# Schedule of the xx input loads for the paired chunks and for the closing chunk pair

A Trainium2 kernel in Tile, reviewed for correctness before it was run.

## The reference

~~~python
import numpy as np
import jax
import jax.numpy as jnp
def _softmax(x, axis=-1):
    return jax.nn.softmax(x, axis=axis)
def _gelu(x):
    return jax.nn.gelu(x, approximate=True)
def _silu(x):
    return jax.nn.silu(x)
def _sigmoid(x):
    return jax.nn.sigmoid(x)
def _layernorm(x, axis=-1, eps=1e-5):
    m = jnp.mean(x, axis=axis, keepdims=True)
    v = jnp.var(x, axis=axis, keepdims=True)
    return (x - m) / jnp.sqrt(v + eps)
def _scatter_add(tgt, idx, src, axis=0):
    return tgt.at[idx].add(src)
def _segment_sum(src, seg, n):
    return jax.ops.segment_sum(src, seg, n)
kernel_name = 'mk_rec_standalone_d1_rec_5a0562'
def setup_inputs(seed: int = 0):
    np.random.seed(seed)
    _w = jnp.asarray
    def _rec_inputs():
        import jax
        import jax.numpy as jnp
        _rk = jax.random.key(seed)
        r_x = -0.000520686 + 1.00062 * jax.random.normal(jax.random.fold_in(_rk, 1), (1024, 64, 16), jnp.float32)
        return r_x
    r_x = _rec_inputs()
    def _L0_rec_setup():
        import jax, jax.numpy as jnp
        import numpy as np
        B, F, E = (2048, 64, 16)
        CROSS = [128, 128, 128]
        def _cin_forward(x, Ws, bs, fc_w, fc_b, split_half=True):
            x0 = x
            h = x
            xs = []
            n = len(Ws)
            for i in range(n):
                z = jnp.einsum('bfe,bge->bfge', x0, h)
                Bn, f0, fh, e = z.shape
                z = z.reshape(Bn, f0 * fh, e)
                y = jnp.einsum('oc,bce->boe', Ws[i], z) + bs[i][None, :, None]
                if split_half and i != n - 1:
                    half = y.shape[1] // 2
                    x_i, h = (y[:, :half, :], y[:, half:, :])
                else:
                    x_i, h = (y, y)
                xs.append(x_i)
            pooled = jnp.sum(jnp.concatenate(xs, axis=1), axis=2)
            return pooled @ fc_w.T + fc_b
        key = jax.random.key(seed)
        ks = jax.random.split(key, 16)
        x = jax.random.normal(ks[0], (B, F, E), dtype=jnp.float32)
        prev = F
        ws, bs = ([], [])
        fc_in = 0
        for i, out_ch in enumerate(CROSS):
            in_ch = F * prev
            s = 1.0 / np.sqrt(in_ch)
            ws.append(jax.random.uniform(ks[1 + 2 * i], (out_ch, in_ch), jnp.float32, -s, s))
            bs.append(jax.random.uniform(ks[2 + 2 * i], (out_ch,), jnp.float32, -s, s))
            if i != len(CROSS) - 1:
                out_ch //= 2
            prev = out_ch
            fc_in += prev
        sfc = 1.0 / np.sqrt(fc_in)
        fc_w = jax.random.uniform(ks[10], (1, fc_in), jnp.float32, -sfc, sfc)
        fc_b = jax.random.uniform(ks[11], (1,), jnp.float32, -sfc, sfc)
        return {'x': x, 'W0': ws[0], 'b0': bs[0], 'W1': ws[1], 'b1': bs[1], 'W2': ws[2], 'b2': bs[2], 'fc_w': fc_w, 'fc_b': fc_b}
    _L0_rec_all = _L0_rec_setup()
    _L0_rec_in = {k: v for k, v in _L0_rec_all.items() if k in ('W0', 'b0', 'W1', 'b1', 'W2', 'b2', 'fc_w', 'fc_b', )}
    del _L0_rec_all
    return {
        "r_x": r_x,
        "L0_rec_W0": _L0_rec_in["W0"],
        "L0_rec_b0": _L0_rec_in["b0"],
        "L0_rec_W1": _L0_rec_in["W1"],
        "L0_rec_b1": _L0_rec_in["b1"],
        "L0_rec_W2": _L0_rec_in["W2"],
        "L0_rec_b2": _L0_rec_in["b2"],
        "L0_rec_fc_w": _L0_rec_in["fc_w"],
        "L0_rec_fc_b": _L0_rec_in["fc_b"],
    }
def reference(r_x, L0_rec_W0, L0_rec_b0, L0_rec_W1, L0_rec_b1, L0_rec_W2, L0_rec_b2, L0_rec_fc_w, L0_rec_fc_b):
    import jax
    import jax.numpy as jnp
    def _L0_rec_ref(x, W0, b0, W1, b1, W2, b2, fc_w, fc_b):
        import jax, jax.numpy as jnp
        import numpy as np
        B, F, E = (2048, 64, 16)
        CROSS = [128, 128, 128]
        def _cin_forward(x, Ws, bs, fc_w, fc_b, split_half=True):
            x0 = x
            h = x
            xs = []
            n = len(Ws)
            for i in range(n):
                z = jnp.einsum('bfe,bge->bfge', x0, h)
                Bn, f0, fh, e = z.shape
                z = z.reshape(Bn, f0 * fh, e)
                y = jnp.einsum('oc,bce->boe', Ws[i], z) + bs[i][None, :, None]
                if split_half and i != n - 1:
                    half = y.shape[1] // 2
                    x_i, h = (y[:, :half, :], y[:, half:, :])
                else:
                    x_i, h = (y, y)
                xs.append(x_i)
            pooled = jnp.sum(jnp.concatenate(xs, axis=1), axis=2)
            return pooled @ fc_w.T + fc_b
        return _cin_forward(x, [W0, W1, W2], [b0, b1, b2], fc_w, fc_b)
    y = _L0_rec_ref(r_x, L0_rec_W0, L0_rec_b0, L0_rec_W1, L0_rec_b1, L0_rec_W2, L0_rec_b2, L0_rec_fc_w, L0_rec_fc_b)
    return y
~~~

## The kernel before

This version deadlocked:

~~~text
DeadlockException: Deadlock detected!
Tile xx_1_796 (needed by I-797, InstDMACopy from kernel.py::109) is waiting for a slot of tag 'xx' of pool 'sp' (bufs=2); all of that tag's slots are held by xx_3_641, xx_4_766.
If the tiles on a line above must be live at the same time, raise bufs= for their tag or give some of them another tag.
  line 809, in kernel: with tile.TileContext(nc) as tc:
~~~

~~~python
from contextlib import ExitStack
import concourse.bass as bass
import concourse.tile as tile
from concourse import mybir
from concourse._compat import with_exitstack
F32 = mybir.dt.float32
AF = mybir.ActivationFunctionType
ALU = mybir.AluOpType
AX = mybir.AxisListType
F = 64
E = 16
B = 1024
CB = 32
N = CB * E
H2 = N // 2
CUT = 24
NCH = B // CB
NI = 4
NJ = 4
NT = NI * NJ
XR = 128 + NI
EXT = 96
HEAD = [2, 3, 0, 1]
NF = len(HEAD)
KEPT = HEAD[-2:]
NV = 200
SQ = slice(96, 128)
QS = 16.0
NZ = 14
SPAN = 31
NPAIR = NCH // 2 - 4
GROUPS = [(j, i) for j in range(2) for i in range(NI) if (j, i) != (1, 0)]
@with_exitstack
def cin_kernel(ctx, tc, xra, xrb, wh, w0r, w1h, w2t, wx1, wx0, vec, out):
    nc = tc.nc
    ctx.enter_context(tc.manual_schedule())
    const = ctx.enter_context(tc.tile_pool(name="const", bufs=1))
    xp = ctx.enter_context(tc.tile_pool(name="xp", bufs=3))
    sp = ctx.enter_context(tc.tile_pool(name="sp", bufs=2))
    ps = ctx.enter_context(tc.tile_pool(name="ps", bufs=2, space=bass.MemoryType.PSUM))
    dr = ctx.enter_context(tc.tile_pool(name="dr", bufs=1, space=bass.MemoryType.DRAM))
    halves = [slice(0, F), slice(F, 128)]
    def const_tile(name, shape):
        return const.tile(shape, F32, tag=name, name=name)
    blocks = [const_tile(f"z{n}", [128, NI, N]) for n in range(NZ)]
    vacant, left = list(range(NZ)), {}
    def take(uses=1):
        n = vacant.pop(0)
        left[n] = uses
        return n
    def used(n, times=1):
        left[n] -= times
        assert left[n] >= 0
        if left[n] == 0:
            vacant.append(n)
    def flat(n):
        return blocks[n].rearrange("p i n -> p (i n)")
    vs = const_tile("vs", [128, NV])
    nc.scalar.dma_start(out=vs, in_=vec)
    fc2, bh1, bh2 = vs[:, 0:1], vs[:, 1:2], vs[0:64, 2:3]
    bcol, fcol, fcb = vs[:, 3:5], vs[:, 5:7], vs[:, 7:8]
    w0ds, fcr = vs[:, 8:72], vs[:, 72:200]
    fv2 = const_tile("fv2", [128, 32])
    nc.scalar.activation(fv2, fc2.to_broadcast([128, 32]), AF.Identity, scale=QS)
    misc = ps.tile([128, N], F32, tag="acc", name="misc", bufs=4)
    zeros = nc.const_aps.tensor(0.0, [128, 128])
    for n in (128,) * 6 + (64,):
        nc.tensor.matmul(misc[:, 0:n], zeros, zeros[:, 0:n], start=True, stop=True)
    shift = const_tile("shift", [128, 96])
    nc.gpsimd.memset(shift, 0.0)
    for base in (0, 64, -64):
        nc.gpsimd.affine_select(
            out=shift, in_=shift, compare_op=ALU.not_equal, fill=1.0, base=base,
            pattern=[[-1, 96]], channel_multiplier=1,
        )
    ones = const_tile("ones", [128, 2])
    nc.gpsimd.memset(ones, 0.0)
    nc.gpsimd.memset(ones[0:64, 0:1], 1.0)
    nc.gpsimd.memset(ones[64:128, 1:2], 1.0)
    w_all = const_tile("w_all", [128, NT, 128])
    ws = const_tile("ws", [128, 5, 2 * NI, F])
    va, vb, v0 = (const_tile(n, [128, F]) for n in ("va", "vb", "v0"))
    res = const_tile("res", [128, 128])
    snaps = [const_tile(f"snap{n}", [128, N]) for n in range(4)]
    uu = const_tile("uu", [128, 2, N])
    xas, xbs, xxs, es = {}, {}, {}, {}
    def load_xa(c, at=slice(0, NI)):
        if c not in xas or at.start == 0:
            xas[c] = xp.tile([128, NI, N], F32, tag="xa", name=f"xa_{c}")
        nc.sync.dma_start(
            out=xas[c][:, at, :],
            in_=bass.AP(
                tensor=xra.tensor, offset=c * XR * N + at.start * N,
                ap=[[N, 128], [1, (at.stop - at.start) * N]],
            ),
        )
    def quarter(c, j):
        xbs.setdefault(c, {})[j] = xp.tile([128, N], F32, tag="xb", name=f"xb_{c}_{j}", bufs=9)
        return xbs[c][j]
    def load_xb(c, *js):
        for j in js or range(NJ):
            nc.sync.dma_start(out=quarter(c, j), in_=xrb[c, :, j, :])
    def load_e(c):
        es[c] = sp.tile([128, N], F32, tag="e", name=f"e_{c}", bufs=4)
        nc.sync.dma_start(out=es[c], in_=xra[c, 0:128])
    def load_xx(k):
        xxs[k] = sp.tile([128, N], F32, tag="xx", name=f"xx_{k}")
        for n in range(2):
            nc.sync.dma_start(out=xxs[k][halves[n]], in_=xra[2 * k + n, 0:F])
    def square(c):
        nc.scalar.activation(es[c][halves[1]], es[c][halves[1]], AF.Square)
    def load_chunk(c):
        load_xa(c)
        load_xb(c)
    c0, c1, c2, c3 = HEAD
    w0b = take()
    w0t = blocks[w0b]
    w2b = [take(), take()]
    w2s = [flat(n) for n in w2b]
    w1b = take()
    w1s = flat(w1b)
    load_xa(c0, slice(0, 1))
    nc.sync.dma_start(out=w0t[:, 0, :], in_=wh)
    load_xa(c0, slice(1, 2))
    load_xa(c0, slice(2, 4))
    load_xa(c1, slice(0, 1))
    nc.sync.dma_start(out=w0t[:, 1:NJ, :], in_=w0r)
    load_xa(c1, slice(1, 4))
    w0s = [w0t[:, j, :].rearrange("p (i v g) -> p i v g", v=2, g=F) for j in range(NJ)]
    xb_gps = [quarter("gps", n) for n in range(2)]
    for k in range(2):
        nc.sync.dma_start(out=w2s[k], in_=w2t[k])
    nc.sync.dma_start(out=w1s, in_=w1h)
    load_xa(c2)
    load_xb(c2)
    def shifted(c, j, tag):
        xbs.setdefault(c, {})[j] = ps.tile(
            [128, N], F32, tag=tag, name=f"xp_{c}_{j}", bufs=4 if tag == "acc" else 2
        )
    def shift_pair(c, js):
        for r, j in enumerate(js):
            for h in range(2):
                at = 4 * (j + 1) + 16 * h
                nc.tensor.matmul(
                    xbs[c][j][halves[h]], shift[halves[r], at : at + F],
                    xas[c][halves[r], 0, :], start=True, stop=True,
                )
    for j, tag in enumerate(("y", "y", "set", "acc")):
        shifted(c0, j, tag)
    shift_pair(c0, (0, 1))
    shift_pair(c0, (2, 3))
    acc = const_tile("acc", [128, 2, NCH // 2, CB])
    hb = const_tile("hb", [128, NF // 2, N])
    accs, zs, ys, parts = {}, {}, {}, {}
    def new_acc(c, n=N, tag="acc"):
        if c == NCH - 1:
            parts[c] = [
                (ps.tile([128, cols.stop - cols.start], F32, tag=tag, name=f"acc_{c}_{n}", bufs=bufs), cols)
                for n, (tag, bufs, cols) in enumerate(
                    (("acc", 4, slice(0, E * CUT)), ("set", 2, slice(E * CUT, N)))
                )
            ]
            return
        accs[c] = ps.tile([128, n], F32, tag=tag, name=f"acc_{c}", bufs=4 if tag == "acc" else 2)
    def product(c, j, first=0, last=NI, engine=nc.vector, uses=1):
        if first == 0:
            zs[c, j] = take(uses)
        at = slice(first, last)
        engine.tensor_tensor(
            blocks[zs[c, j]][:, at, :], xas[c][:, at, :],
            xbs[c][j].unsqueeze(1).to_broadcast([128, last - first, N]), ALU.mult,
        )
    def pieces(c):
        return parts[c] if c in parts else [(accs[c], slice(0, N))]
    def half_contract(c, *js, last=None):
        for j in js:
            for i in range(NI):
                t = j * NI + i
                for n in range(2):
                    nc.tensor.matmul(
                        accs[c][halves[n]], w_all[:, t, 0:64],
                        blocks[zs[c, j]][:, i, n * H2 : (n + 1) * H2],
                        start=(t == 0), stop=(j == last and i == NI - 1),
                    )
            used(zs[c, j])
    def keep_h1(c):
        for n in range(2):
            nc.scalar.activation(
                hb[halves[c % 2], c // 2, n * H2 : (n + 1) * H2], accs[c][halves[n]],
                AF.Identity, bias=bh1[halves[n]],
            )
    def head_q_tile(k, j, i):
        t = j * NI + i
        for c in (2 * k, 2 * k + 1):
            nc.tensor.matmul(
                accs[c][halves[1 - c % 2]], w_all[:, t, 64:128], blocks[zs[c, j]][:, i, :],
                start=(t == 0), stop=False, skip_group_check=True,
            )
            used(zs[c, j])
    def factors(c, snap=3, which=slice(0, 1)):
        h = halves[c % 2]
        for acc_c, cols in pieces(c)[which]:
            q = snaps[snap][h, cols]
            nc.scalar.activation(
                q, acc_c[64 - h.start : 128 - h.start], AF.Identity, scale=1.0 / QS
            )
            if c in HEAD:
                hc = hb[h, c // 2, :]
                nc.vector.tensor_tensor(hc, acc_c[h], hc, ALU.add)
                nc.vector.tensor_tensor(uu[h, 0, :], hc, q, ALU.mult)
                continue
            nc.vector.scalar_tensor_tensor(
                uu[h, 0, cols], acc_c[h], bh1[h], q, ALU.add, ALU.mult
            )
    def x_v0x(k):
        nc.vector.scalar_tensor_tensor(uu[:, 1, :], ys[k], cx, xxs[k], ALU.add, ALU.mult)
    def sums(k, rows=slice(0, 128), of=slice(0, 2), half=slice(0, CB)):
        nc.vector.tensor_reduce(
            acc[rows, of, k, half],
            uu[rows, of, E * half.start : E * half.stop].rearrange("p k (b e) -> p k b e", e=E),
            AX.X,
            ALU.add,
        )
    def h1_weights(j, other=None):
        nc.vector.tensor_tensor(
            w_all[:, j * NI : (j + 1) * NI, 0:64], w0s[j][:, :, 0, :],
            w0s[j][:, :, 1, :] if other is None else other, ALU.add,
        )
    new_acc(c0, H2)
    w0p = ps.tile([128, 2, NI, F], F32, tag="set", name="w0p")
    w0q = misc.rearrange("p (j i g) -> p j i g", i=NI, g=F)
    w0o = [w0p[:, 0], w0p[:, 1], w0q[:, 0], w0q[:, 1]]
    nc.scalar.copy(w0o[0], w0s[0][:, :, 1, :])
    h1_weights(0, w0o[0])
    nc.scalar.copy(xb_gps[0], xbs[c0][1])
    xbs[c0][1] = xb_gps[0]
    for i in ((0, 2), (2, 3), (3, 4)):
        product(c0, 1, *i, engine=nc.gpsimd)
    product(c0, 0, 0, 1)
    product(c0, 0, 1, 2)
    product(c0, 0, 2, NI)
    nc.scalar.copy(w0o[1], w0s[1][:, :, 1, :])
    product(c0, 2, 0, 2)
    h1_weights(1, w0o[1])
    product(c0, 2, 2, NI)
    for j in (2, 3):
        nc.scalar.copy(w0o[j], w0s[j][:, :, 1, :])
    for j in (2, 3):
        h1_weights(j, w0o[j])
    used(w0b)
    half_contract(c0, 0)
    for j, tag in ((0, "y"), (3, "acc"), (1, "y"), (2, "set")):
        shifted(c1, j, tag)
    shift_pair(c1, (0, 3))
    half_contract(c0, 1)
    shift_pair(c1, (1, 2))
    new_acc(c1, H2)
    nc.scalar.copy(xb_gps[1], xbs[c1][3])
    xbs[c1][3] = xb_gps[1]
    product(c0, 3)
    load_chunk(c3)
    half_contract(c0, 2, 3, last=3)
    keep_h1(c0)
    for j in range(NJ - 1):
        product(c1, j)
    product(c1, NJ - 1, engine=nc.gpsimd)
    v2b = take()
    v2r = flat(v2b)[:, 0:1024].rearrange("p (n c) -> p n c", n=2)
    v2t = res[:, 0:F]
    for n in range(2):
        pv = ps.tile([128, 512], F32, tag=("set", "y")[n], name=f"pv2_{n}")
        for k in range(4):
            nc.tensor.matmul(
                pv[32 * k : 32 * k + 32], fv2, w2s[n][:, k * 512 : (k + 1) * 512],
                start=True, stop=True,
                tile_position=(0, 32 * k),
            )
        nc.vector.transpose(v2r[:, n, :], pv)
        used(w2b[n])
    v2q = v2r.rearrange("p n (s r) -> p (n s) r", r=32)[:, :, 0]
    for h in range(2):
        at = slice(32 * h, 32 * h + 32)
        nc.vector.tensor_copy(v2t[halves[h], at], v2q[halves[h]])
        nc.scalar.copy(v2t[halves[1 - h], at], v2q[halves[h]])
    used(v2b)
    half_contract(c1, 0, 3, 1)
    mb = take()
    m_sb = blocks[mb]
    pms = [
        ps.tile([128, N], F32, tag=tag, name=f"pm_{m}", bufs=4 if tag == "acc" else 2)
        for m, tag in enumerate(("acc", "set", "y", "y"))
    ]
    for m in (0, 1):
        for n in range(2):
            for h in range(2):
                nc.tensor.matmul(
                    pms[m + 2 * n][halves[h ^ n]], v2t[halves[h]],
                    w1s[halves[h], (m + 2 * n) * N : (m + 2 * n + 1) * N], start=True, stop=True,
                )
    used(w1b)
    cx = const_tile("cx", [128, 1])
    pcx = ps.tile([128, 1], F32, tag="acc", name="pcx", bufs=4)
    for to in halves:
        nc.tensor.matmul(pcx[to], v2t[0:64], bh2, start=True, stop=True)
    xb2 = ps.tile([128, N], F32, tag="set", name=f"xp_{c2}_{NJ - 1}")
    nc.scalar.copy(xb2, xbs[c2][NJ - 1])
    xbs[c2][NJ - 1] = xb2
    for m in (0, 2, 1, 3):
        nc.scalar.copy(m_sb[:, m, :], pms[m])
    half_contract(c1, 2, last=2)
    md = dr.tile([EXT, EXT, F], F32, tag="md", name="md")
    row = EXT * F
    def m_ap(f1, f2, dims):
        return bass.AP(tensor=md.tensor, offset=md.offset + f1 * row + f2 * F, ap=dims)
    m_rows = m_sb.rearrange("p m c -> p (m c)")
    for half, queue in enumerate((nc.sync, nc.scalar)):
        queue.dma_start(
            out=m_ap(0, 32 * half, [[row, F], [1, 32 * F]]), in_=m_rows[halves[half]]
        )
    nc.sync.dma_start(out=m_ap(64, 32, [[row, 32], [1, 32 * F]]), in_=m_rows[64:96])
    nc.sync.dma_start(out=m_ap(32, 64, [[row, 32], [1, 32 * F]]), in_=m_rows[32:64])
    nc.sync.dma_start(out=m_ap(64, 64, [[row, 32], [1, 4 * F]]), in_=m_rows[0:32, 0 : 4 * F])
    nc.sync.dma_start(
        out=m_ap(64, 68, [[row, 4], [4 * F, 7], [1, 4 * F]]),
        in_=m_rows[0:4, 4 * F :].rearrange("p (k c) -> p k c", c=4 * F),
    )
    used(mb)
    for j in (0, 1):
        xb3 = ps.tile([128, N], F32, tag="y", name=f"xp_{c3}_{j}")
        nc.scalar.copy(xb3, xbs[c3][j])
        xbs[c3][j] = xb3
    nc.scalar.activation(cx, pcx, AF.Identity, scale=1.0 / QS)
    keep_h1(c1)
    new_acc(c2, H2)
    for j in range(NJ):
        product(c2, j, uses=1 + NI)
    product(c3, NJ - 1, engine=nc.gpsimd, uses=1 + NI)
    nc.gpsimd.tensor_tensor(
        ws[:, 0], w_all[:, 8:16, 0:64], w_all[:, 0:8, 0:64], ALU.subtract
    )
    half_contract(c2, *range(NJ), last=3)
    msb = take()
    ms = flat(msb).rearrange("p (v t g) -> p v t g", v=2, g=F)
    def skewed(f1, f2, dims):
        at = len(dims) - 2
        return m_ap(f1, f2, dims[:at] + [[row + F, F]] + dims[at:])
    queues = (nc.sync, nc.scalar)
    def read_columns(j, queue, half):
        queue.dma_start(
            out=ms[halves[half], 1, j * NI : (j + 1) * NI],
            in_=skewed(0, 16 * half + 4 * (j + 1), [[row, NI], [1, F]]),
        )
    def read_rows(js, queue, half):
        queue.dma_start(
            out=ms[halves[half], 0].rearrange("p (j i) g -> p j (i g)", i=NI)[:, js],
            in_=skewed(
                16 * half + 4 * (js.start + 1), 0, [[4 * row, js.stop - js.start], [1, NI * F]]
            ),
        )
    for half, queue in enumerate(queues):
        read_rows(slice(0, 1), queue, half)
        read_columns(0, queue, half)
        read_rows(slice(1, NJ), queue, half)
    new_acc(c3, H2)
    for j in range(NJ - 1):
        product(c3, j, uses=1 + NI)
    keep_h1(c2)
    half_contract(c3, 0, 3, 1, 2, last=2)
    for j in range(1, NJ):
        for half in range(2):
            read_columns(j, nc.scalar if half and j == 2 else nc.sync, half)
    nc.sync.dma_start(out=va[halves[1]], in_=m_ap(0, 0, [[row + F, F], [1, F]]))
    def q_weights(j):
        at = slice(j * NI, (j + 1) * NI)
        nc.vector.tensor_tensor(w_all[:, at, 64:128], ms[:, 0, at], ms[:, 1, at], ALU.add)
    keep_h1(c3)
    for j in range(NJ):
        q_weights(j)
    used(msb)
    nc.vector.memset(w_all[SQ, (NJ - 1) * NI, 64:128], 0.0)
    load_chunk(4)
    for n in (4, 5, 0, 1):
        load_e(n)
    for c in KEPT:
        new_acc(c, tag="set")
    for t in range(NT):
        head_q_tile(0, t // NI, t % NI)
    nc.gpsimd.tensor_tensor(ws[:, 2], w_all[:, 0:8, 0:64], w_all[:, 0:8, 64:128], ALU.subtract)
    nc.gpsimd.tensor_tensor(ws[:, 1], ws[:, 0], w_all[:, 0:8, 64:128], ALU.add)
    nc.gpsimd.tensor_tensor(ws[:, 3], w_all[:, 8:16, 64:128], ws[:, 1], ALU.subtract)
    nc.gpsimd.tensor_tensor(vb[halves[1]], va[halves[1]], w0ds[halves[1]], ALU.subtract)
    nc.scalar.activation(ws[:, 4], w_all[:, 8:16, 0:64], AF.Identity, scale=-1.0)
    nc.scalar.activation(ws[:, 4, NI], ws[:, 2, NI], AF.Identity, scale=-1.0)
    cst = const_tile("cst", [128, 1])
    csl = const_tile("csl", [128, 1])
    nc.gpsimd.memset(acc[64:128, 0, NCH // 2 - 1, CUT:], 0.0)
    ops = []
    def at(when, fn, *args, **flags):
        ops.append((when, len(ops), fn, args, flags))
    def zipped(when, *columns):
        for n, column in enumerate(columns):
            for m, (fn, *args) in enumerate(column):
                at(when + m + n / len(columns), fn, *args)
    def mm(out, w, rhs, start=False, stop=False):
        nc.tensor.matmul(out, w, rhs, start=start, stop=stop, skip_group_check=True)
    wxs = {}
    def load_wx(v, wx):
        wxs[v] = take()
        nc.sync.dma_start(out=flat(wxs[v]), in_=wx)
    def weigh(v, fc):
        w = flat(wxs[v]).rearrange("p (k c) -> p k c", c=F)
        nc.gpsimd.tensor_tensor(w, w, fc.unsqueeze(1).to_broadcast([128, 32, F]), ALU.mult)
    def add_up(v):
        w = flat(wxs[v]).rearrange("p (k c) -> p k c", c=F)
        nc.vector.tensor_reduce(shift[:, 32 * v : 32 * v + 32], w, AX.X, ALU.add)
        used(wxs[v])
    def place(v, out, scale):
        for m in range(2):
            nc.scalar.activation(
                out[halves[0], 32 * m : 32 * m + 32],
                shift[halves[m], 32 * v : 32 * v + 32], AF.Identity, scale=scale,
            )
    def second(c, j):
        bank = ps.tile([128, N], F32, tag="y", name=f"xp_{c}_{j}")
        nc.scalar.copy(bank, xbs[c][j])
        xbs[c][j] = bank
    def plain_product(when, c, j):
        at(when - 2.6, second, c, j)
        at(when, product, c, j, uses=NI)
    def q_extra(c, w, out=None, start=False):
        for acc_c, cols in [(out, slice(0, N))] if out is not None else pieces(c):
            mm(acc_c[halves[1 - c % 2]], w, es[c][:, cols], start=start)
    def h_extra(c, out=None, start=False):
        for acc_c, cols in [(out, slice(0, N))] if out is not None else pieces(c):
            mm(acc_c[halves[c % 2]], w0ds[halves[1]], es[c][halves[1], cols], start=start)
    def v0x(c, tag):
        if c // 2 not in ys:
            ys[c // 2] = ps.tile(
                [128, N], F32, tag=tag, name=f"y_{c // 2}", bufs=4 if tag == "acc" else 2
            )
        mm(ys[c // 2][halves[c % 2]], v0[halves[0]], es[c][halves[0]], start=True, stop=True)
    def extras(k, tag, start_q=False, start_h=False):
        return [
            [
                (q_extra, 2 * k + 1 - n, va, None, start_q),
                (h_extra, 2 * k + n, None, start_h),
                (v0x, 2 * k + n, tag),
            ]
            for n in range(2)
        ]
    def contract(c, j, i, piece=0, start=False):
        acc_c, cols = pieces(c)[piece]
        t, z = j * NI + i, blocks[zs[c, j]][:, i, cols]
        start = start and t == 0
        if c % 2 == 0:
            mm(acc_c, w_all[:, t], z, start=start)
        else:
            for n in range(2):
                mm(acc_c[halves[n]], w_all[:, t, 64 * (1 - n) : 64 * (2 - n)], z, start=start)
        if piece == len(pieces(c)) - 1:
            used(zs[c, j])
    def contract_all(when, c, piece=0, start=False):
        for t in range(NT):
            at(when + t, contract, c, t // NI, t % NI, piece, start)
    def w_bank(p, name, tag, bufs):
        if name not in p:
            p[name] = ps.tile([128, N], F32, tag=tag, name=f"{name}_{p['k']}", bufs=bufs)
        return p[name]
    def alpha(p):
        return w_bank(p, "alpha", "acc", 4)[p["A"]]
    def delta(p):
        return w_bank(p, "delta", "acc", 4)[p["O"]]
    def beta(p):
        return w_bank(p, "beta", "set", 2)[p["O"]]
    def w_job(p, out, w, t, name, start=False):
        j, i = t // NI % 2, t % NI
        b = p[name][j]
        mm(out(p), w[:, t], blocks[b][:, i, :], start=start)
        used(b)
    def w_run(p, out, w, name, start=False, at_t=0):
        return [
            (w_job, p, out, w, j * NI + i + at_t, name, start and n == 0)
            for n, (j, i) in enumerate(GROUPS)
        ]
    wh_all, wq_all = w_all[:, :, 0:64], w_all[:, :, 64:128]
    s1, s2, s3, s4, neg = (ws[:, n] for n in range(5))
    def w_product(p, c, j, name, uses):
        p.setdefault(name, {})[j % 2] = b = take(uses)
        nc.vector.tensor_tensor(
            blocks[b], xas[c], xbs[c][j].unsqueeze(1).to_broadcast([128, NI, N]), ALU.mult
        )
    def w_both(p, j):
        bank = xbs[p["b"]][j + 2]
        nc.vector.tensor_tensor(bank, bank, xbs[p["b"]][j], ALU.add)
        xbs[p["b"]][j] = bank
    def w_mix(p, j, out, in0, in1):
        if out not in p:
            p[out] = {}
        if j not in p[out]:
            p[out][j] = take(9 if j == 0 else 7)
        o, x, y = p[out][j], p[in0][j], p[in1][j]
        tiles = slice(j, NI)
        nc.gpsimd.tensor_tensor(
            blocks[o][:, tiles], blocks[x][:, tiles], blocks[y][:, tiles], ALU.subtract
        )
        for b in (x, y):
            if b != o:
                used(b)
    def snap_p1(p):
        nc.scalar.copy(snaps[0][p["O"]], alpha(p))
    def snap_u2(p):
        nc.scalar.activation(snaps[1][p["O"]], alpha(p), AF.Identity, bias=bh1[p["A"]])
    def snap_p7(p):
        nc.scalar.copy(snaps[2][p["A"]], delta(p))
    def w_hb(p):
        hb_ = snaps[2][p["A"]]
        nc.vector.scalar_tensor_tensor(hb_, alpha(p), bh1[p["A"]], hb_, ALU.add, ALU.add)
    def w_qa(p):
        q = snaps[0][p["O"]]
        nc.vector.tensor_tensor(q, beta(p), q, ALU.add)
    def w_ha(p):
        nc.vector.tensor_tensor(delta(p), delta(p), snaps[1][p["O"]], ALU.add)
    def w_uu(p, x, out, factor):
        nc.vector.scalar_tensor_tensor(
            uu[p[out], 0], x(p), 1.0 / QS, factor[p[out]], ALU.mult, ALU.mult
        )
    def load_pair(t, p):
        a, b = p["a"], p["b"]
        at(t - 34, load_xa, b)
        at(t - 33.5, load_xb, b, 2, 0)
        at(t - 28, load_xa, a)
        at(t - 27.9, load_xb, a, 0)
        at(t - 27.8, load_xb, b, 3, 1)
        at(t - 27.7, load_xb, a, 1, 2, 3)
        for c in (b, a):
            at(t + 12, load_e, c)
        at(t - 25.9, load_xx, p["k"])
    def make_pair(t, p):
        a, b = p["a"], p["b"]
        for when, c, j, name, uses in (
            (-21.4, b, 2, "B22", 5), (-15.8, a, 0, "X", 5), (-12.2, b, 3, "B22", 6),
            (-2, a, 1, "X", 6), (1.6, a, 2, "B21", 5), (4.2, a, 3, "B21", 6),
        ):
            at(t + when - 2.7, second, c, j)
            at(t + when, w_product, p, c, j, name, uses)
        for j, (d, t3) in enumerate(((-18.7, -18.4), (-9.5, -6.1))):
            at(t + d, w_both, p, j)
            at(t + t3, w_product, p, b, j, "T3", 9)
        for when, j, *names in (
            (-7, 0, "T2", "T3", "X"), (0.7, 1, "T2", "T3", "X"),
            (4.7, 0, "T3", "B22", "T2"), (10, 1, "T3", "B22", "T2"),
            (14, 0, "T2", "T2", "B21"), (19.3, 1, "T2", "T2", "B21"),
        ):
            at(t + when, w_mix, p, j, *names)
        at(t + 19.5, square, b)
        at(t + 19.6, square, a)
    def first_fill(p):
        a = p["a"]
        return [
            (w_job, p, beta, wq_all, NI, "X"), (w_job, p, delta, wh_all, NI, "X"),
            (w_job, p, beta, wq_all, NT - NI, "B21"),
            (lambda: q_extra(a, va, p["beta"]),),
        ]
    def second_fill(p):
        a = p["a"]
        return [
            (w_job, p, delta, wh_all, NT - NI, "B21"),
            (lambda: h_extra(a, p["delta"]),), (v0x, a, "set"),
        ]
    def late_run(p):
        b = p["b"]
        return [
            (w_job, p, alpha, neg, NI, "T3"), (w_job, p, alpha, s4, NI, "B22"),
        ] + w_run(p, alpha, s4, "B22") + [(lambda: q_extra(b, vb, p["alpha"]),)]
    def window(t, p, fill, late):
        b = p["b"]
        zipped(
            t,
            w_run(p, alpha, wq_all, "X", True) + fill[0] + w_run(p, alpha, s2, "T2")
            + fill[1] + w_run(p, alpha, s1, "T3")
            + [
                (w_job, p, alpha, wh_all, NI, "T3"), (w_job, p, alpha, s1, NI, "B22"),
                (lambda: h_extra(b, p["alpha"]),), (v0x, b, "set"),
            ],
            w_run(p, delta, s3, "T3", True) + late
            + w_run(p, beta, wq_all, "B21", True, 2 * NI) + w_run(p, delta, neg, "T2"),
        )
        at(t + 6.8, snap_p1, p)
        at(t + 6.9, snap_p7, p)
        at(t + 6.8 + len(fill[0]) + 7, snap_u2, p)
    def end_pair(t, p, whens):
        hb_, qa, uub, ha, uua, xv, add = whens
        at(t + hb_, w_hb, p)
        at(t + qa, w_qa, p)
        at(t + uub, w_uu, p, alpha, "A", snaps[2])
        at(t + ha, w_ha, p)
        at(t + uua, w_uu, p, delta, "O", snaps[0])
        at(t + xv, x_v0x, p["k"])
        at(t + add, sums, p["k"])
    at(-6, load_chunk, 5)
    at(-4, load_wx, 1, wx1)
    at(8, weigh, 1, fcr[:, 64:128])
    at(17.4, add_up, 1)
    at(17.5, place, 1, va, QS)
    at(17.6, place, 1, vb, QS)
    at(-3, load_xa, 2)
    at(-2, load_wx, 0, wx0)
    at(15, weigh, 0, fcr[:, 0:64])
    at(22.9, add_up, 0)
    at(23, place, 0, v0, 1.0)
    at(-1.9, load_xx, 0)
    at(-1.8, load_xx, 2)
    for n in (4, 5, 0, 1):
        at(26, square, n)
    for j in range(NJ):
        plain_product(-5 + 3 * j, 4, j)
    for j in range(NJ - 1):
        plain_product(7 + 2.6 * j, 5, j)
    at(2, product, 5, NJ - 1, engine=nc.gpsimd, uses=NI)
    at(4, load_xb, 2)
    at(9, load_xa, 3)
    at(9.8, load_xb, 3)
    for j in range(NJ - 1):
        plain_product(14.8 + 2.6 * j, 2, j)
    at(11, product, 2, NJ - 1, engine=nc.gpsimd, uses=NI)
    for j in range(2):
        plain_product(24 + 2.6 * j, 3, j)
    for j in range(2, NJ):
        at(17 + 5 * (j - 2), product, 3, j, engine=nc.gpsimd, uses=NI)
    for c in (4, 5):
        at(-0.5, new_acc, c)
        contract_all(16 * (c - 4), c, start=True)
    zipped(32, *extras(2, "y"))
    for n in (2, 3):
        at(34.9, load_e, n)
        at(36, square, n)
        at(34.95, new_acc, n)
    for t in range(NT):
        at(35 + t, head_q_tile, 1, t // NI, t % NI)
    at(37, x_v0x, 2)
    at(37.5, factors, 4)
    at(38, factors, 5)
    at(39, sums, 2)
    T0 = 52
    pairs = []
    for n in range(NPAIR):
        k = n + 3
        s = k % 2
        p = {"k": k, "A": halves[s], "O": halves[1 - s], "b": 2 * k + s, "a": 2 * k + 1 - s}
        pairs.append(p)
        t = T0 + SPAN * n
        load_pair(t, p)
        make_pair(t, p)
        if n == 0:
            lists = extras(0, "y", start_h=True), extras(1, "y", start_h=True)
            window(t, p, (lists[0][1], lists[1][1]), lists[0][0] + lists[1][0])
            for m, f in enumerate((0, 1)):
                u = t + 11 + 10 * m
                at(u + 0.1, x_v0x, m)
                for c in (2 * m, 2 * m + 1):
                    at(u + 0.2, factors, c)
                at(u + 0.3, sums, m)
                if m == 0:
                    at(u + 0.4, load_xx, 1)
        else:
            q = pairs[-2]
            window(t, p, (first_fill(q), second_fill(q)), late_run(q))
            end_pair(t, q, (0.7, 11.7, 17.9, 22.3, 23.2, 24, 27.5))
    NP = NCH // 2
    QP = NP // 4
    res = res.rearrange("p (k b) -> p k b", b=CB)
    outs = out.rearrange("(k h b) o -> h k (b o)", h=2, b=CB)
    po = []
    def pool(k0, k1, part=0, **flags):
        g, at = k0 // QP, slice(k0 % QP, (k1 - 1) % QP + 1)
        nc.tensor.matmul(
            po[0][32 * g : 32 * g + 2, at, :], ones, acc[:, part, k0:k1, :],
            tile_position=(0, 32 * g), skip_group_check=True, **flags,
        )
    def finish(k0, k1, queue):
        g, at = k0 // QP, slice(k0 % QP, (k1 - 1) % QP + 1)
        rows = slice(32 * g, 32 * g + 2)
        nc.scalar.activation(
            res[rows, at, :], po[0][rows, at, :], AF.Identity, bias=cst[rows]
        )
        queue.dma_start(out=outs[:, k0:k1, :], in_=res[rows, at, :])
    def constant():
        pc = ps.tile([128, 1], F32, tag="y", name="pc")
        for j in range(2):
            nc.tensor.matmul(
                pc, fcol[:, j : j + 1].to_broadcast([128, 128]), bcol[:, j : j + 1],
                start=(j == 0), stop=(j == 1),
            )
        nc.scalar.activation(cst, pc, AF.Identity, bias=fcb, scale=float(E))
        nc.scalar.activation(csl, cst, AF.Identity, scale=1.0 / (128 * E))
    at(15.5, constant)
    c, k = NCH - 1, NP - 1
    t, q = T0 + SPAN * NPAIR, pairs[-1]
    for n in (c - 1, c):
        at(t - 31, load_xa, n)
        at(t - 30.5, load_xb, n)
        at(t - 11, load_e, n)
        at(t - 3, square, n)
        for j in range(NJ):
            plain_product(t - 22.8 + 3.3 * (j + 4 * (n % 2)), n, j)
    at(t - 0.1, new_acc, c - 1)
    at(t + 11.9, new_acc, c)
    at(t - 30, load_xx, k)
    lists = extras(k, "y", True, True)
    zipped(
        t, first_fill(q) + second_fill(q)[:1] + lists[1][:1] + second_fill(q)[1:], late_run(q)
    )
    end_pair(t, q, (0.7, 4, 11, 8, 9, 9.5, 13))
    t += 12
    zipped(t, lists[0], lists[1][1:])
    t += 3
    contract_all(t, c - 1)
    contract_all(t + NT, c)
    first, last = slice(0, CUT), slice(E * CUT, N)
    at(t + 4, x_v0x, k)
    def before_last():
        factors(c - 1, 3)
        sums(k, of=slice(1, 2))
        sums(k, slice(0, 64), slice(0, 1))
        done = acc[:, :, 0:k, :]
        nc.vector.tensor_tensor(done[:, 0], done[:, 0], done[:, 1], ALU.add)
        po.append(ps.tile([128, QP, CB], F32, tag="set", name="po"))
    def pools():
        quarters = [(n, min(n + QP, k)) for n in range(0, NP, QP)]
        for m in quarters:
            pool(*m, start=True, stop=True)
        pool(k, NP, 1, start=True, stop=False)
        for m in quarters:
            finish(*m, nc.sync)
    at(t + NT - 0.5, before_last)
    at(t + NT + 7.5, pools)
    at(t + 2 * NT - 0.4, factors, c, 3)
    at(t + 2 * NT - 0.3, sums, k, slice(64, 128), slice(0, 1), first)
    contract_all(t + 2 * NT, c, 1)
    for when, n, fn, args, flags in sorted(ops, key=lambda op: op[:2]):
        fn(*args, **flags)
    factors(c, 3, slice(1, 2))
    pool(NP - 1, NP, start=False, stop=True)
    pl = ps.tile([1, N - E * CUT], F32, tag="acc", name="pl", bufs=4)
    nc.tensor.matmul(pl, ones[:, 1:2], uu[:, 1, last], start=True, stop=False)
    nc.tensor.matmul(
        pl, csl, nc.const_aps.tensor(1.0, [128, N - E * CUT]), start=False, stop=False
    )
    nc.tensor.matmul(pl, ones[:, 1:2], uu[:, 0, last], start=False, stop=True)
    rows, (even, odd) = slice(96, 98), (outs[0:1, NP - 1], outs[1:2, NP - 1])
    nc.scalar.activation(
        res[rows, QP - 1], po[0][rows, QP - 1], AF.Identity, bias=cst[rows]
    )
    nc.sync.dma_start(out=even, in_=res[96:97, QP - 1])
    nc.sync.dma_start(out=odd[:, first], in_=res[97:98, QP - 1, first])
    rl = hb[0:1, 0, 0 : CB - CUT]
    nc.vector.tensor_reduce(rl, pl.rearrange("p (b e) -> p b e", e=E), AX.X, ALU.add)
    nc.sync.dma_start(out=odd[:, CUT:], in_=rl)
def kernel(r_x, L0_rec_W0, L0_rec_b0, L0_rec_W1, L0_rec_b1, L0_rec_W2, L0_rec_b2, L0_rec_fc_w, L0_rec_fc_b):
    import numpy as np
    import concourse.bacc as bacc
    from concourse.bass_utils import run_bass_kernel_spmd as run
    p = np.arange(128)[:, None]
    t = np.arange(NT)[None, :]
    f = (p % F + t % NI) % F
    g = (p % F + 16 * (p // F) + 4 * (t // NI + 1)) % F
    x = np.asarray(r_x).reshape(NCH, CB, F, E).transpose(0, 2, 1, 3).reshape(NCH, F, N)
    xra = x[:, np.arange(XR) % F]
    xrb = x[:, g[:, ::NI]]
    w0 = np.asarray(L0_rec_W0).reshape(128, F, F)
    w1 = np.asarray(L0_rec_W1).reshape(128, F, F)
    w2 = np.asarray(L0_rec_W2).reshape(128, F, F)
    w0p = np.stack([w0[64:, f, g], w0[64:, g, f]]).transpose(2, 3, 0, 1)
    d = np.arange(F)
    w0p[SQ, NT - NI] = 0
    w0p = w0p.reshape(128, NJ, N)
    w1q = w1[64:].reshape(64, 2, 2, 16 * F)
    w1q = np.stack([w1q[:, :, 0], w1q[:, ::-1, 1]], axis=2).transpose(1, 0, 2, 3).reshape(128, 32 * F)
    b0, b1, b2 = (np.asarray(b) for b in (L0_rec_b0, L0_rec_b1, L0_rec_b2))
    fc = np.asarray(L0_rec_fc_w)[0]
    vec = np.concatenate([
        np.stack([
            fc[128:], np.tile(b0[64:], 2), np.tile(b1[64:], 2), np.concatenate([b0[:64], b1[:64]]),
            b2, fc[:128], fc[128:], np.full(128, np.asarray(L0_rec_fc_b)[0]),
        ], axis=1),
        np.tile(w0[64:, d, d].T, (2, 1)),
        np.tile(fc[:128], (128, 1)),
    ], axis=1)
    def summed(w):
        return w.reshape(w.shape[0], F, 2, 32).transpose(2, 1, 3, 0).reshape(128, -1)
    ins = {
        "xra": xra,
        "xrb": xrb,
        "wh": w0p[:, 0],
        "w0r": w0p[:, 1:],
        "w1h": w1q,
        "w2t": w2.reshape(128, 2, 2, 16, 2, 32).transpose(2, 0, 1, 4, 3, 5).reshape(2, 128, 32 * F),
        "wx1": summed(w1[:64]),
        "wx0": summed(w0[:64]),
        "vec": vec,
    }
    nc = bacc.Bacc("TRN2", target_bir_lowering=False, num_devices=1)
    arrays, args = {}, []
    for name, a in ins.items():
        a = np.ascontiguousarray(a)
        arrays[f"in_{name}"] = a
        args.append(nc.dram_tensor(f"in_{name}", a.shape, mybir.dt.from_np(a.dtype), kind="ExternalInput").ap())
    o = nc.dram_tensor("out_0", (B, 1), F32, kind="ExternalOutput").ap()
    with tile.TileContext(nc) as tc:
        cin_kernel(tc, *args, o)
    r = run(nc, [arrays], core_ids=[0])
    return r.results[0]["out_0"]
~~~

## The change

The `xx` tag has two slots, and the loads for later pairs were issued so early that they took both slots before `xx_1` could be loaded. The change issues each pair's `load_xx` after its window is well under way, next to `load_e`. The closing pair's load is issued shortly before its own tail. From `xx_1` on, load order then matches use order, so two slots suffice without more SBUF.

~~~diff
--- before.py
+++ after.py
@@ -533,9 +533,9 @@
         at(t - 27.8, load_xb, b, 3, 1)
         at(t - 27.7, load_xb, a, 1, 2, 3)
         for c in (b, a):
             at(t + 12, load_e, c)
-        at(t - 25.9, load_xx, p["k"])
+        at(t + 12.2, load_xx, p["k"])
     def make_pair(t, p):
         a, b = p["a"], p["b"]
         for when, c, j, name, uses in (
             (-21.4, b, 2, "B22", 5), (-15.8, a, 0, "X", 5), (-12.2, b, 3, "B22", 6),
@@ -704,9 +704,9 @@
         for j in range(NJ):
             plain_product(t - 22.8 + 3.3 * (j + 4 * (n % 2)), n, j)
     at(t - 0.1, new_acc, c - 1)
     at(t + 11.9, new_acc, c)
-    at(t - 30, load_xx, k)
+    at(t - 6, load_xx, k)
     lists = extras(k, "y", True, True)
     zipped(
         t, first_fill(q) + second_fill(q)[:1] + lists[1][:1] + second_fill(q)[1:], late_run(q)
     )
~~~

## The check

The check is the build for the chip, then a run in the instruction-level simulator with its race detector on. The run must end, and the outputs must be finite and agree with the reference within bounds. The ways it can end:

A. it passes
B. a data race: two accesses to the same memory (SBUF, PSUM or DRAM) that nothing orders, a PSUM bank conflict among them
C. a semaphore race: a wait that different increments can meet, or an increment or clear that is not ordered with a wait and can change what the wait sees
D. deadlock or hang: instructions wait on each other for ever, whether the build finds the cycle, the simulator stops, or the run times out
E. NaN or inf turns up in an output or on the way
F. wrong values: finite, but they differ from the reference by more than the check allows
G. a read of memory that was never written or still holds another tile's data, or an access out of bounds
H. the build refuses the kernel: no space, an operand or instruction that the hardware rules do not allow, or a check of the builder such as low-precision accumulation
I. the chip stops the program with an error

## The review, before the run

**The xx slots (the changed lines).** The write order is now `xx_0` (-1.9), `xx_2` (-1.8), `xx_1` (63.4), `xx_3` (64.2), `xx_4` (95.2), and so on every 31.
- The readers are `x_v0x` at 37 for k=2, 63.1 for k=0, 73.1 for k=1, 107 for k=3 and 138 for k=4.
- `xx_1` takes the slot of `xx_2`, `xx_3` that of `xx_0`, and `xx_4` that of `xx_1`.
- At the end, `xx_13` is read at 417 and `xx_15` is loaded at 418. It is read at 443.
- Every release comes before the load that needs it, so the reported cycle is gone.

**Other tags past the old stopping point.**
- `xa` (3 slots): at most b, a and the previous a are live. Safe.
- `xb` (9): eight quarters per pair plus one left over. Safe.
- `e` (4): a pair's tiles load at t+12 and are last read by t+51, while the pair after next loads at t+74. `e_31` ties with its predecessor's last read at 413, and that read was appended first. Safe.
- `acc` (4): alpha and delta of two pairs. `acc_2` and `acc_3` are released at 73.2, before alpha of k=4 at 83. Safe.
- `set` (2): beta is live t+17.5 to t+42.7, and `ys` t+31 to t+55. Safe.
- `y` (2): around 64.5 two new tiles meet one still live until 64.6. The vector product that frees it needs neither of them. Safe.
- The `z` blocks are taken and freed in emission order. That emission already completed before the deadlock report, and the change does not alter it.

**The snaps halves.** Consecutive pairs swap `A` and `O`, so `snaps[0..2]` are not overwritten early.

**The extra terms of the paired chunks (least trusted).** `alpha(p)` is the `A` half of its bank; `beta(p)` and `delta(p)` are the `O` halves. `A` is `halves[s]`, with b = 2k+s and a = 2k+1-s.
- `h_extra` writes `halves[c % 2]`, which is `A` for b and `O` for a. Both agree with their readers.
- `q_extra` writes `acc_c[halves[1 - c % 2]]`. That suits ordinary chunks, whose q lies opposite h, but it is also used with `out=p["beta"]` and `out=p["alpha"]`.
- For k=3: s=1, A=`halves[1]`, O=`halves[0]`, b=7, a=6. `q_extra(6, va, beta)` writes `halves[1]`, while `w_qa` reads `beta(p)` in `halves[0]`.
- `q_extra(7, vb, alpha)` writes `halves[0]`, while `w_uu` reads `alpha(p)` in `halves[1]`.

The diagonal and linear q terms for chunks 6 to 29 therefore land where nobody reads. Chunk b also keeps the `w0ds` term that `vb = va - w0ds` was meant to cancel. The linear term carries the whole second-layer output, so the error is not a rounding matter.

Those matmuls also run with `start=False` on a half that this tile never started. The Trainium skill's PSUM page says the first matmul clears bits only in the quadrants it writes. The stray half can therefore add to old data without an error. The simulator might object to that as stale data, but the result is never read.

**The tail order.** The first `zipped` of the tail puts `late_run(q)` at 424.5, and `end_pair` puts `w_hb` at 424.7.
- `late_run` first adds `neg[NI]` times T3 to alpha, the step that begins turning h into q.
- `w_hb` then reads alpha as h for chunk 28 with that term already added.
- In the steady windows `late_run` starts at t+7.5, after `w_hb`, and is right.

**Races and rules.** Tile orders same-tile PSUM and SBUF accesses in program order, so both faults above are ordered accesses with wrong content. Vector operations take at most one PSUM tensor input: `w_both` pairs the bank with an SBUF quarter. The changed loads keep their shapes, and `x_v0x` waits for both halves of `xx`.

Chances: A 5%, B 2%, C 1%, D 4%, E 3%, F 74%, G 9%, H 1%, I 1%.

Forecast: F.

## The result

The version read memory that it had not written, or went out of bounds.

~~~text
RuntimeError: Attempt to read data for psum tensor beta_3_809 (id: 57) accessed memory that's potentially conflicting with
  - acc_0_442 (line 164, id: 25)
~~~

## The repair

A later version passed the same check. Against the failing version:

~~~diff
--- before.py
+++ after.py
@@ -428,8 +428,9 @@
         at(when - 2.6, second, c, j)
         at(when, product, c, j, uses=NI)
     def q_extra(c, w, out=None, start=False):
+        half = halves[c % 2 if out is not None else 1 - c % 2]
         for acc_c, cols in [(out, slice(0, N))] if out is not None else pieces(c):
-            mm(acc_c[halves[1 - c % 2]], w, es[c][:, cols], start=start)
+            mm(acc_c[half], w, es[c][:, cols], start=start)
     def h_extra(c, out=None, start=False):
         for acc_c, cols in [(out, slice(0, N))] if out is not None else pieces(c):
             mm(acc_c[halves[c % 2]], w0ds[halves[1]], es[c][halves[1], cols], start=start)
@@ -549,7 +550,7 @@
         for when, j, *names in (
             (-7, 0, "T2", "T3", "X"), (0.7, 1, "T2", "T3", "X"),
             (4.7, 0, "T3", "B22", "T2"), (10, 1, "T3", "B22", "T2"),
-            (14, 0, "T2", "T2", "B21"), (19.3, 1, "T2", "T2", "B21"),
+            (15.2, 0, "T2", "T2", "B21"), (20.5, 1, "T2", "T2", "B21"),
         ):
             at(t + when, w_mix, p, j, *names)
         at(t + 19.5, square, b)
@@ -707,11 +708,10 @@
     at(t + 11.9, new_acc, c)
     at(t - 6, load_xx, k)
     lists = extras(k, "y", True, True)
-    zipped(
-        t, first_fill(q) + second_fill(q)[:1] + lists[1][:1] + second_fill(q)[1:], late_run(q)
-    )
-    end_pair(t, q, (0.7, 4, 11, 8, 9, 9.5, 13))
-    t += 12
+    zipped(t, first_fill(q) + second_fill(q)[:1] + lists[1][:1] + second_fill(q)[1:])
+    zipped(t + 2.5, late_run(q))
+    end_pair(t, q, (0.7, 4.5, 12.8, 8.5, 9, 9.5, 13.5))
+    t += 13
     zipped(t, lists[0], lists[1][1:])
     t += 3
     contract_all(t, c - 1)
~~~

## Which parts matter

Each of these was run through the same check:

- only the part of the repair at lines 431 to 432 (from `for acc_c, cols in [(out, slice(0, N))] if out is not None else pieces`) of the failing version: gave wrong values ("output 0 (1024, 1): relative error 1.850e+00 (under 2e-2 is asked for); farthest at (487, 0): 4.6253557205200195 for 0.28137966990470886")
- only the part of the repair at lines 552 to 552 (from `(14, 0, "T2", "T2", "B21"), (19.3, 1, "T2", "T2", "B21"),`) of the failing version: read memory that it had not written, or went out of bounds, as before
- only the part of the repair at lines 710 to 714 (from `zipped(`) of the failing version: read memory that it had not written, or went out of bounds, as before
- the repair without its part at lines 431 to 432 (from `for acc_c, cols in [(out, slice(0, N))] if out is not None else pieces`) of the failing version: read memory that it had not written, or went out of bounds, as before
- the repair without its part at lines 552 to 552 (from `(14, 0, "T2", "T2", "B21"), (19.3, 1, "T2", "T2", "B21"),`) of the failing version: gave wrong values ("output 0 (1024, 1): relative error 1.835e+00 (under 2e-2 is asked for); farthest at (487, 0): 4.6253557205200195 for 0.28137966990470886")
- the repair without its part at lines 710 to 714 (from `zipped(`) of the failing version: gave wrong values ("output 0 (1024, 1): relative error 6.525e-02 (under 2e-2 is asked for); farthest at (896, 0): 0.9369162321090698 for 0.07642936706542969")

## Why

**The fault.** It lies in `q_extra`, which the printed change does not touch. Its matmul is `mm(acc_c[halves[1 - c % 2]], w, es[c][:, cols], start=start)`.

For an ordinary chunk, h sits in `halves[c % 2]` and q in the other half, so that index is right. The paired chunks lay their banks out differently. With `s = k % 2`, `b` is `2 * k + s` and `A` is `halves[s]`, so `A` is `halves[b % 2]`. In the same way `O` is `halves[a % 2]`. `beta(p)` uses only `O`, and `alpha(p)` uses only `A`. So both `q_extra(a, va, p["beta"])` and `q_extra(b, vb, p["alpha"])` address the unused half, for every pair.

**How the message comes about.** For k=3, a is 6, `O` is `halves[0]`, and the stray half is `halves[1]`.
- `KEPT` is chunks 0 and 1, and `new_acc(c, tag="set")` puts their banks in the two `set` slots. `beta_3` is the next tile of that tag, first written at 65.5, after `factors` read chunks 0 and 1 at 63.2. The message shows that it got the slot of `acc_0`.
- The `start=True` job of `beta_3` writes `halves[0]` only. `halves[1]` was written for `acc_0`, by `head_q_tile` and then at 59 by the ordinary `q_extra` of chunk 0, so its written-bits are set.
- `first_fill` for k=3 runs in the window that opens at 83. Its `q_extra` is the eleventh entry of the first column, at 93. With `start=False` on set bits it adds, so it reads bytes that still belong to `acc_0`, and the simulator stops.
- The stray write into `alpha_3` comes at 99.5, which fits the message naming beta.

**The repair.** Lines 431 to 432 choose `halves[c % 2]` when `out` is given. Alone, this part removes the stop. The rest of the repair without it stops as before. It cures the fault and does not merely quiet the check: the terms now enter the half that `w_qa` and `w_uu` read, and the matmul adds to a group that was started.

**Two further faults stood behind it,** both giving wrong values:
- Line 552. From k=4 on, `first_fill` has four entries, so the `s2` jobs on block 0 of `T2` run at t+11 to t+14. The in-place `w_mix` of `T2` was also at t+14. `make_pair` is called before `window`, so the tie puts the `w_mix` first, and the job for (0, 3) reads a block already changed. The repair moves it to 15.2. Without this part the error is 1.835. The shift of the other block from 19.3 to 20.5 was not tested apart; its `s2` jobs, which read the old content, end by t+17.
- Lines 710 to 714. `late_run(q)` began at t+0.5, and `w_hb` reads alpha at t+0.7. Without this part the error is 6.525e-02, farthest at 896, the first row of chunk 28, which is b of the last pair. The runs do not split this part. By the code, the late start of `late_run` matters, and the `end_pair` times follow it.

Neither of these two parts alone changes the first failure. The moved `load_xx` calls cured the deadlock and have no part in the stop. Since the version before failed at the build, its runtime behaviour with the same `q_extra` was never seen.

## On a chip

Yes: by the code the q terms land in halves that nobody reads, and the halves that are read lack them, so the output would be wrong (not run). The addition to old bytes would raise no error: the Trainium skill's PSUM page says that a `first_mm` matmul clears bits only in the quadrants it writes, and that a matmul without it adds wherever the bit is still set.

## The review in hindsight

The review found the cause: it worked out k=3, named `q_extra(6, va, beta)` and saw that `start=False` meets a half "that this tile never started". It then chose F and left G at 9%.

The step that went wrong is "The simulator might object to that as stale data, but the result is never read." This takes the consumer's read as the only one that counts. An accumulating matmul reads its own destination, and that comes before any output is compared. Naming the previous tenant of the `set` slot, `acc_0`, whose bits in `halves[1]` were set by `head_q_tile`, would have settled the order.

The tail finding was right and the run at (896, 0) bears it out. The `z` blocks were closed on take and free counts alone. Whether each in-place `w_mix` follows the jobs that read the old content was not checked, and the tie at t+14 was missed there.

## What to carry to other kernels

When a helper that picks a half of a PSUM bank gains a second kind of destination, work out the half for one even and one odd case against the reader's half. A matmul with `start=False` adds where the written-bits are set, so on a region that its tile never started and whose bits an earlier tenant left set it is itself a read of that tenant's bytes, and here the simulator stopped there before wrong values could show. In a schedule sorted by time, also check ties between an in-place update and the last reader of the old content. After a deadlock is cleared, review all the code behind it, because none of it has run yet.
